# A change to a kernel

A Trainium2 kernel in raw Bass for eight cores. Each change is traced through the code before it is run; then its result is given, and at the end why.

## The inputs

From the reference program:

~~~python
kernel_name = 'mk_seq_postln_d1_jaxref_2048_bf9530'
def setup_inputs(seed: int = 0):
    np.random.seed(seed)
    _w = jnp.asarray
    def _L0_attn_setup():
        import jax, jax.numpy as jnp
        import numpy as np
        D_MODEL = 2048
        N_HEADS = 32
        N_KV_HEADS = 8
        HEAD_DIM = D_MODEL // N_HEADS
        ROPE_THETA = 10000.0
        def _build_rope_cache(seq_len, head_dim, theta):
            half = head_dim // 2
            inv_freq = 1.0 / theta ** (jnp.arange(half, dtype=jnp.float32) / half)
            pos = jnp.arange(seq_len, dtype=jnp.float32)
            freqs = jnp.outer(pos, inv_freq)
            return (jnp.cos(freqs), jnp.sin(freqs))
        def _apply_rope(x, cos, sin):
            x_even = x[..., ::2]
            x_odd = x[..., 1::2]
            c = cos[None, None]
            s = sin[None, None]
            rot_even = x_even * c - x_odd * s
            rot_odd = x_even * s + x_odd * c
            return jnp.stack((rot_even, rot_odd), axis=-1).reshape(x.shape)
        key = jax.random.key(seed)
        k0, k1, k2, k3, k4 = jax.random.split(key, 5)
        B, S = (2, 2048)
        scale = 0.02
        x = jax.random.normal(k0, (B, S, D_MODEL), dtype=jnp.float32)
        Wq = jax.random.normal(k1, (D_MODEL, N_HEADS * HEAD_DIM), dtype=jnp.float32) * scale
        Wk = jax.random.normal(k2, (D_MODEL, N_KV_HEADS * HEAD_DIM), dtype=jnp.float32) * scale
        Wv = jax.random.normal(k3, (D_MODEL, N_KV_HEADS * HEAD_DIM), dtype=jnp.float32) * scale
        Wo = jax.random.normal(k4, (D_MODEL, D_MODEL), dtype=jnp.float32) * scale
        return {'x': x, 'Wq': Wq, 'Wk': Wk, 'Wv': Wv, 'Wo': Wo}
    _L0_attn_in = _L0_attn_setup()
    def _L0_ffn_setup():
        import jax, jax.numpy as jnp
        import numpy as np
        DIM = 2048
        HID = 5632
        ZERO_POINT = 128.0
        def _qlinear(x, wq, scale):
            W = (wq.astype(jnp.float32) - ZERO_POINT) * scale[:, None]
            return jnp.einsum('bsd,hd->bsh', x, W)
        key = jax.random.key(seed)
        ks = jax.random.split(key, 7)
        B, S = (4, 2048)
        sg = jax.random.uniform(ks[1], (HID,)) * (0.02 / np.sqrt(DIM)) + 0.0001
        su = jax.random.uniform(ks[3], (HID,)) * (0.02 / np.sqrt(DIM)) + 0.0001
        sd = jax.random.uniform(ks[5], (DIM,)) * (0.02 / np.sqrt(HID)) + 0.0001
        return {'x': jax.random.normal(ks[0], (B, S, DIM), dtype=jnp.float32), 'wq_gate': jax.random.randint(ks[2], (HID, DIM), 0, 256, dtype=jnp.int32), 's_gate': sg, 'wq_up': jax.random.randint(ks[4], (HID, DIM), 0, 256, dtype=jnp.int32), 's_up': su, 'wq_down': jax.random.randint(ks[6], (DIM, HID), 0, 256, dtype=jnp.int32), 's_down': sd}
    _L0_ffn_in = _L0_ffn_setup()
    _d = {
        "L0_attn_x": _L0_attn_in["x"],
        "L0_attn_Wq": _L0_attn_in["Wq"],
        "L0_attn_Wk": _L0_attn_in["Wk"],
        "L0_attn_Wv": _L0_attn_in["Wv"],
        "L0_attn_Wo": _L0_attn_in["Wo"],
        "L0_ffn_wq_gate": _L0_ffn_in["wq_gate"],
        "L0_ffn_s_gate": _L0_ffn_in["s_gate"],
        "L0_ffn_wq_up": _L0_ffn_in["wq_up"],
        "L0_ffn_s_up": _L0_ffn_in["s_up"],
        "L0_ffn_wq_down": _L0_ffn_in["wq_down"],
        "L0_ffn_s_down": _L0_ffn_in["s_down"],
    }
    _x0 = _d["L0_attn_x"]
    _d["L0_attn_x"] = jax.random.normal(jax.random.fold_in(jax.random.key(seed), 1), (4, 2048, 2048), dtype=_x0.dtype)
    del _x0
    return _d
~~~

## The kernel

This version passes the check below. Parts that the changes do not touch are left out, as marked.

~~~python
import os
import numpy as np
import ml_dtypes
from contextlib import ExitStack
import concourse.bass as bass
import concourse.mybir as mybir
from concourse.bass_utils import run_bass_kernel_spmd
F32 = mybir.dt.float32
BF16 = mybir.dt.bfloat16
I32 = mybir.dt.int32
AF = mybir.ActivationFunctionType
ALU = mybir.AluOpType
B, S, D = 4, 2048, 2048
NHQ, NKV, HD = 32, 8, 64
HID = 5632
THETA = 10000.0
EPS = 1e-5
ND = D // 128
NH = HID // 128
NO = 1024
NT = 8
GRP = 11
NG = NH // GRP
EXPB = -24.0
KB = 1024
_EVEN = [h for h in range(NHQ) if (h // 4) % 2 == 0]
_ODD = [h for h in range(NHQ) if (h // 4) % 2 == 1]
SLOT_HEADS = []
# ... lines 29 to 31 left out
NP = NHQ // 2
UNITS = []
for _b, _us in ((0, [[(0, 0)], [(1, 0)], [(2, 1), (6, 3)], [(3, 1), (7, 3)], [(4, 2), (5, 2)]]),
                (1, [[(_k, 0)] for _k in range(10)] + [[(10, 1), (14, 3)], [(11, 1), (15, 3)],
                                                       [(12, 2), (13, 2)]])):
    for _us1 in _us:
        _segs, _o = [], 0
        for _kc, _lo in _us1:
            _segs.append((_kc, _lo, _o, 512 - 128 * _lo))
            _o += 512 - 128 * _lo
        UNITS.append((_b, _segs, _us1[0][0] // 2 >= 4 * _b))
NU = len(UNITS)
BLOCK = [range(0, 5), range(5, 18)]
MASKED = [u for u in range(NU) if UNITS[u][2]]
NM = len(MASKED)
R = 8
PV_AT = {0: (1, (13, 14)), 1: (1, (15, 16, 17)), 2: (0, (15, 16, 17)), 6: (0, (0, 1)), 7: (1, (0, 1, 2)),
         8: (0, (2, 3, 4)), 9: (1, (3, 4)), 11: (1, (5,)), 13: (0, (5, 6, 7, 8)), 14: (1, (6, 7, 8)),
         15: (1, (9, 10, 11, 12)), 16: (0, (9, 10, 11, 12, 13, 14))}
Q_AT = {0: (0, 3), 1: (3, 4), 2: (4, 5), 3: (5, 8), 4: (8, 12), 5: (12, 16), 6: (16, 19), 8: (19, 20),
        9: (20, 22), 10: (22, 25), 11: (25, 29), 12: (29, 32)}
Q_FIRST = (8, 11)
WO_AT = {4: (0, 4), 5: (4, 8), 6: (8, 11), 8: (11, 12), 9: (12, 14), 10: (14, 17), 11: (17, 21), 12: (21, 24),
         13: (24, 25), 14: (25, 26), 17: (26, 30)}
def _pv_order():
    order = []
    for p in range(NP + 1):
        for u in sorted(PV_AT):
            turn, units = PV_AT[u]
            pp = p - 1 if units[0] > u else p
            if 0 <= pp < NP:
                order += [(pp, w, turn) for w in units]
    return order
PV_ORDER = _pv_order()
PV_POS = {k: i for i, k in enumerate(PV_ORDER)}
PV_UNIT = {(p, u): 1 + max(PV_POS[p, u, k] for k in range(2)) for p in range(NP) for u in range(NU)}
PV_BLOCK = {(p, b): max(PV_UNIT[p, u] for u in BLOCK[b]) for p in range(NP) for b in range(2)}
PV_FIRST = {(p, b): min(PV_POS[p, u, k] for u in BLOCK[b] for k in range(2)) for p in range(NP) for b in range(2)}
SEQ = [(0, 0), (1, 0), (0, 1), (1, 1)] + [(c, th) for c in range(2, NH) for th in range(2)]
DONE = [max(q for q, s in enumerate(SEQ) if s[0] == c) + 1 for c in range(NH)]
WBANK = [6, 7, 0, 1, 2, 3, 4, 5]
def _own_positions(half):
    return np.concatenate([np.arange((2 * s + half) * 128, (2 * s + half + 1) * 128) for s in range(NT)])
def build_program():
    nc = bass.Bass("TRN2", target_bir_lowering=False)
    x_d = nc.dram_tensor("x", [4, 128, ND * 512], F32, kind="ExternalInput").ap()
    xt_d = nc.dram_tensor("xt", [NT, 128, D], F32, kind="ExternalInput").ap()
    wq_d = nc.dram_tensor("wq", [16, 128, 2048], F32, kind="ExternalInput").ap()
    wk_d = nc.dram_tensor("wk", [8, 128, 1024], F32, kind="ExternalInput").ap()
    wv_d = nc.dram_tensor("wv", [8, 128, 1024], F32, kind="ExternalInput").ap()
    wo_d = nc.dram_tensor("wo", [4, 128, ND * 512], F32, kind="ExternalInput").ap()
    wg_d = nc.dram_tensor("wg", [NH, 128, 2048], I32, kind="ExternalInput").ap()
    wu_d = nc.dram_tensor("wu", [NH, 128, 2048], I32, kind="ExternalInput").ap()
    wd_d = nc.dram_tensor("wd", [NH, 128, 2048], I32, kind="ExternalInput").ap()
    sg_d = nc.dram_tensor("sg", [128, NH], F32, kind="ExternalInput").ap()
    su_d = nc.dram_tensor("su", [128, NH], F32, kind="ExternalInput").ap()
    sd_d = nc.dram_tensor("sd", [128, D], F32, kind="ExternalInput").ap()
    id_d = nc.dram_tensor("ident", [128, 128], F32, kind="ExternalInput").ap()
    ck_d = nc.dram_tensor("ck", [128, S], F32, kind="ExternalInput").ap()
    sk_d = nc.dram_tensor("sk", [128, S], F32, kind="ExternalInput").ap()
    msk_d = nc.dram_tensor("msk", [128, 256], F32, kind="ExternalInput").ap()
    out_d = nc.dram_tensor("out", [NT, 128, D], F32, kind="ExternalOutput").ap()
    st = ExitStack()
    with st:
        arena = st.enter_context(nc.sbuf_tensor("arena", [128, 206 * KB], mybir.dt.uint8))
        base0 = 16512
        def at(name, off, cols, dt):
            return nc.alloc_sbuf_tensor_at(name, [128, cols], dt, offset=base0 + off)
        def sem(name):
            return st.enter_context(nc.semaphore(name))
# ... lines 102 to 112 left out
        A_ = 6 * KB
        Xf = at("Xf", A_, ND * S, BF16)
        X32 = at("X32", A_, NT * D, F32)
        T_ = A_ + 64 * KB
        Ck = at("Ck", T_, S, F32)
        Sk = at("Sk", T_ + 8 * KB, S, F32)
        K_ = T_ + 16 * KB
        kT = at("kT", K_, 4 * S, BF16)
        SdB = at("SdB", K_ + 8 * KB, D, F32)
        O_ = K_ + 16 * KB
        Wk = at("Wk", O_, ND * 512, BF16)
        Wv = at("Wv", O_ + 16 * KB, ND * 512, BF16)
        AoT = at("AoT", O_, 16 * NO, BF16)
        V_ = O_ + 32 * KB
        Vst = at("Vst", V_, 16 * 768, BF16)
        Xn = [at(f"Xn{i}", V_ + 16 * KB + i * 4 * KB, D, BF16) for i in range(2)]
        At = [at(f"At{i}", V_ + i * 2 * KB, NO, BF16) for i in range(GRP)]
        E_ = V_ + 24 * KB
        ExpT = at("ExpT", E_, R * 1024, BF16)
        Tmp = [at(f"Tmp{i}", E_ + 12 * KB + i * 2 * KB, 512, F32) for i in range(2)]
        L_ = E_ + 16 * KB
        Wq = [at(f"Wq{i}", L_ + (i + 1) * 4 * KB, 2048, BF16) for i in range(3)]
        qT = [at(f"qT{i}", L_ + 16 * KB + i * 2 * KB, NO, BF16) for i in range(2)]
        Sh = [at(f"Sh{i}", L_ + 20 * KB + i * 2 * KB, 512, F32) for i in range(2)]
        T1 = [at(f"T1{i}", L_ + 24 * KB + i * 2 * KB, 512, F32) for i in range(2)]
        Pc = [at(f"Pc{i}", L_ + i * 2 * KB, 512, F32) for i in range(2)]
        Tr = at("Tr", L_ + 28 * KB, 512, F32)
        RB = at("RB", L_ + 30 * KB, 512, F32)
        Xb = at("Xb", L_, ND * NO, BF16)
        Woa = [at(f"Woa{i}", o, 12 * 512, BF16) for i, o in enumerate((L_ + 4 * KB, K_, V_, E_))]
        Wob = [at(f"Wob{i}", o, 4 * 512, BF16)
               for i, o in enumerate((L_ + 24 * KB, K_ + 12 * KB, V_ + 12 * KB, E_ + 12 * KB))]
        Wg = [at(f"Wg{i}", o, 2048, BF16) for i, o in enumerate((T_, T_ + 8 * KB, K_))]
# ... lines 146 to 148 left out
        with ExitStack() as ps:
            Bk = [ps.enter_context(nc.psum_tensor(f"Bk{i}", [128, 512], F32)) for i in range(8)]
        with ExitStack() as ps:
            Ps = [ps.enter_context(nc.psum_tensor(f"Ps{i}", [128, 1024], F32)) for i in range(2)]
            Po = [ps.enter_context(nc.psum_tensor(f"Po{i}", [128, 512], F32)) for i in range(2)]
            Pq = [ps.enter_context(nc.psum_tensor(f"Pq{i}", [128, 512], F32)) for i in range(2)]
        with ExitStack() as ps:
            Pt = [ps.enter_context(nc.psum_tensor(f"Pt{i}", [128, 1024], BF16)) for i in range(8)]
        s_scal, s_const, s_sd = (sem(n) for n in ("scal", "const", "sd"))
# ... lines 158 to 162 left out
        s_wq = [sem(f"wq{i}") for i in range(3)]
        s_xt = [sem(f"xt{i}") for i in range(4)]
        s_wo = [sem(f"wo{i}") for i in range(4)]
        s_wob = [sem(f"wob{i}") for i in range(4)]
        s_wg = [sem(f"wg{i}") for i in range(3)]
        s_wu = [sem(f"wu{i}") for i in range(3)]
        s_wd = [sem(f"wd{i}") for i in range(GRP)]
        s_one, s_k, s_v, s_q, s_vcp, s_sh, s_t1, s_ss, s_rd = (
            sem(n) for n in ("one", "k", "v", "q", "vcp", "sh", "t1", "ss", "rd"))
        s_s, s_e, s_m, s_pv, s_qh, s_wh, s_po, s_nt, s_norm = (
            sem(n) for n in ("s", "e", "m", "pv", "qh", "wh", "po", "nt", "norm"))
        s_y, s_res, s_bn, s_ag, s_sq, s_rs, s_nb, s_xn, s_tp, s_xbv, s_xba, s_xf = (
            sem(n) for n in ("y", "res", "bn", "ag", "sq", "rs", "nb", "xn", "tp", "xbv", "xba", "xf"))
        s_dg, s_du, s_dd, s_g, s_u, s_silu, s_a, s_dn, s_tm, s_ev, s_o, s_oh, s_out = (
            sem(n) for n in ("dg", "du", "dd", "g", "u", "silu", "a", "dn", "tm", "ev", "o", "oh", "outs"))
        Xf3 = Xf[:].rearrange("p (d t) -> p d t", t=S)
        def pe_k(t, nb, j, dcs):
            for dc in dcs:
                mm = t.matmul(Bk[j][:], Wk[:, dc * 512 + j * 128: dc * 512 + (j + 1) * 128],
                              Xf[:, dc * S + nb * 512: dc * S + (nb + 1) * 512],
                              start=(dc == 0), stop=(dc == 15))
            return mm
        def pe_v(t, nb, tt, bank, dcs):
            for dc in dcs:
                mm = t.matmul(Bk[bank][:],
                              Xf[:, dc * S + nb * 512 + tt * 128: dc * S + nb * 512 + (tt + 1) * 128],
                              Wv[:, dc * 512:(dc + 1) * 512], start=(dc == 0), stop=(dc == 15))
            return mm
        def pe_q(t, p, b, out, dcs):
            for dc in dcs:
                rhs = Xf[:, dc * S + b * 1024: dc * S + (b + 1) * 1024].rearrange(
                    "p (s c) -> p s c", c=256)[:, :, 0:128]
                mm = t.matmul(out.rearrange("p (s c) -> p s c", c=128),
                              Wq[p % 3][:, dc * 128:(dc + 1) * 128], rhs,
                              start=(dc == 0), stop=(dc == 15))
            return mm
        def pe_kv(t):
            for pc in range(8):
# ... lines 201 to 208 left out
                for tt in range(4):
                    mm = pe_v(t, 0, tt, 4 + tt, dcs)
                    if pc == 7:
                        mm.then_inc(s_v, 1)
            for nb in (1, 2):
                for pc in range(4):
                    t.wait_ge(s_x[4 * (nb - 1) + pc], 16)
                    for tt in range(4):
                        if pc == 0:
                            t.wait_ge(s_vcp, 4 * (nb - 1) + tt + 1)
                        mm = pe_v(t, nb, tt, 4 + tt, range(4 * pc, 4 * pc + 4))
                        if pc == 3:
                            mm.then_inc(s_v, 1)
                for j in range(4):
                    t.wait_ge(s_t1, 4 * (nb - 1) + j + 1)
                    pe_k(t, nb, j, range(16)).then_inc(s_k, 1)
            for pc in range(4):
                t.wait_ge(s_x[8 + pc], 16)
            for j in range(4):
                t.wait_ge(s_t1, 8 + j + 1)
                pe_k(t, 3, j, range(16)).then_inc(s_k, 1)
            t.wait_ge(s_wq[0], 16)
            for b in range(2):
                t.wait_ge(s_vcp, 8 + b + 1)
                pe_q(t, 0, b, Bk[4 + b][:], range(16)).then_inc(s_q, 1)
            for tt in range(4):
                if tt < 2:
                    t.wait_ge(s_vcp, 8 + 2 + tt + 1)
                else:
                    t.wait_ge(s_t1, 16 + tt - 2 + 1)
                pe_v(t, 3, tt, (6, 7, 4, 5)[tt], range(16)).then_inc(s_v, 1)
        def act_kv(a):
            a.wait_ge(s_one, 1)
            for kc in range(16):
                bank = 4 + kc % 4 if kc < 12 else (6, 7, 4, 5)[kc - 12]
                a.wait_ge(s_v, kc + 1)
                src = Bk[bank][:].rearrange("p (g e c) -> p g e c", e=2, c=64)
                dst = Vst[:, kc * 768:(kc + 1) * 768].rearrange("p (g e c) -> p g e c", e=3, c=64)
                a.copy(dst[:, :, 0:3:2, :], src).then_inc(s_vcp, 1)
        def dve_rope_in(v, r, src, cos, w):
            if r >= 2:
                v.wait_ge(s_rd, r - 1)
            v.stream_shuffle(Sh[r % 2][:], src, [i ^ 1 for i in range(32)]).then_inc(s_sh, 1)
            v.tensor_tensor(T1[r % 2][:].rearrange("p (s c) -> p s c", c=w),
                            src.rearrange("p (s c) -> p s c", c=w), cos, ALU.mult).then_inc(s_t1, 1)
        def dve_rope_sin(v, r, sin, w):
            sh = Sh[r % 2][:].rearrange("p (s c) -> p s c", c=w)
            v.wait_ge(s_sh, r + 1)
            v.tensor_tensor(sh, sh, sin, ALU.mult).then_inc(s_ss, 1)
        def rope_add(eng, r, dst):
            eng.wait_ge(s_t1, r + 1)
            eng.wait_ge(s_ss, r + 1)
            eng.tensor_tensor(dst, T1[r % 2][:], Sh[r % 2][:], ALU.add).then_inc(s_rd, 1)
        def dve_q_in(v, p, b, src):
            v.wait_ge(s_q, 2 * p + b + 1)
            cos = Ck[:, b * 1024:(b + 1) * 1024].rearrange("p (s c) -> p s c", c=256)[:, :, 0:128]
            dve_rope_in(v, 16 + 2 * p + b, src, cos, 128)
        def dve_q_sin(v, p, b):
            sin = Sk[:, b * 1024:(b + 1) * 1024].rearrange("p (s c) -> p s c", c=256)[:, :, 0:128]
            dve_rope_sin(v, 16 + 2 * p + b, sin, 128)
        def q_add(eng, p, b):
            if p >= 2:
                eng.wait_ge(s_s, NU * (p - 1))
            rope_add(eng, 16 + 2 * p + b, qT[p % 2][:, b * 512:(b + 1) * 512])
        def dve_kv(v):
            v.memset(Vst[:].rearrange("p (k e c) -> p k e c", e=3, c=64)[:, :, 1:2, :],
                     1.0).then_inc(s_one, 1)
            for r in range(16):
                nb, j = r // 4, r % 4
                if j == 0:
                    v.wait_ge(s_tab[nb], 32)
                v.wait_ge(s_k, r + 1)
                cos = Ck[:, nb * 512:(nb + 1) * 512].rearrange("p (s c) -> p s c", c=512)
                sin = Sk[:, nb * 512:(nb + 1) * 512].rearrange("p (s c) -> p s c", c=512)
                dve_rope_in(v, r, Bk[j][:], cos, 512)
                dve_rope_sin(v, r, sin, 512)
                rope_add(v, r, kT[:, j * S + nb * 512: j * S + (nb + 1) * 512])
            for b in range(2):
                dve_q_in(v, 0, b, Bk[4 + b][:])
                dve_q_sin(v, 0, b)
                q_add(v, 0, b)
        def pe_scores(t, p, u):
            b, segs, masked = UNITS[u]
            n, gp = NU * p + u, p // 4
            if n >= 2:
                t.wait_ge(s_e, n - 1)
            if u == BLOCK[b][0]:
                t.wait_ge(s_rd, 16 + 2 * p + b + 1)
            for kc, lo, o, w in segs:
                for e in range(2):
                    mm = t.matmul(Ps[n % 2][:, e * 512 + o: e * 512 + o + w],
                                  kT[64 * e:64 * e + 64, gp * S + kc * 128: gp * S + (kc + 1) * 128],
                                  qT[p % 2][64 * e:64 * e + 64, b * 512 + lo * 128:(b + 1) * 512],
                                  start=True, stop=True)
            mm.then_inc(s_s, 1)
        def pe_pv(t, p, turn, units):
            gp = p // 4
            for u in units:
                b, segs, masked = UNITS[u]
                n, pos = NU * p + u, PV_POS[p, u, turn]
                if pos >= 1 and PV_ORDER[pos - 1][2] != turn:
                    t.wait_ge(s_pv, pos)
                if pos < PV_POS[p, u, 1 - turn]:
                    t.wait_ge(s_e, n + 1)
                    if masked:
                        t.wait_ge(s_m, NM * p + MASKED.index(u) + 1)
                if pos == PV_FIRST[p, b] and p + b >= 1:
                    t.wait_ge(s_po, 2 * (2 * p + b))
                for kc, lo, o, w in segs:
                    for r in range(2):
                        e = r ^ turn
                        rows = slice(64 * r, 64 * r + 64)
                        c = (n % R) * 1024 + e * 512 + o
                        v0 = kc * 768 + gp * 192 + 64 * e
                        mm = t.matmul(Po[e][:, lo * 128:512], Vst[rows, v0:v0 + 128], ExpT[rows, c:c + w],
                                      start=(pos == PV_FIRST[p, b]),
                                      stop=(pos + 1 == PV_BLOCK[p, b] and kc == segs[-1][0]))
                mm.then_inc(s_pv, 1)
        def pe_q_half(t, p, n):
            turn, dc = n // 16, n % 16
            for r in range(2):
                b = r ^ turn
                rows = slice(64 * r, 64 * r + 64)
                rhs = Xf[rows, dc * S + b * 1024: dc * S + (b + 1) * 1024].rearrange(
                    "p (s c) -> p s c", c=256)[:, :, 0:128]
                mm = t.matmul(Pq[b][:].rearrange("p (s c) -> p s c", c=128),
                              Wq[p % 3][rows, dc * 128:(dc + 1) * 128], rhs,
                              start=(n == 0), stop=(n == 31))
            return mm
        def pe_q_step(t, p, lo, hi):
            if lo == 0:
                t.wait_ge(s_wq[p % 3], 16 * (p // 3 + 1))
                if p >= 2:
                    t.wait_ge(s_t1, 16 + 2 * p)
            for n in range(lo, hi):
                if n == 16:
                    t.wait_ge(s_qh, p)
                mm = pe_q_half(t, p, n)
                if n == 15:
                    mm.then_inc(s_qh, 1)
                if n == 31:
                    mm.then_inc(s_q, 2)
        def pe_wo_half(t, n):
            turn, dc = n // 15, n % 15
            if n == 0:
                t.wait_ge(s_wo[0], 16)
                t.wait_ge(s_t1, 48)
                t.wait_ge(s_norm, 28)
            if n == 12:
                t.wait_ge(s_wob[0], 16)
            if n == 14:
                t.wait_ge(s_norm, 29)
            if n == 15:
                t.wait_ge(s_wh, 1)
            for r in range(2):
                tt = r ^ turn
                rows = slice(64 * r, 64 * r + 64)
                mm = t.matmul(Bk[WBANK[tt]][:], AoT[rows, dc * NO + tt * 128: dc * NO + (tt + 1) * 128],
                              wo_rows(0, dc)[rows, :], start=(n == 0), stop=False)
            if n % 15 == 14:
                mm.then_inc(s_wh, 1)
        def pe_attn(t):
            t.wait_ge(s_vcp, 16)
            for p in range(NP + 1):
                for u in range(NU):
                    if p < NP:
                        pe_scores(t, p, u)
                    if u in Q_FIRST and p < NP - 1:
                        pe_q_step(t, p + 1, *Q_AT[u])
                    if u in PV_AT:
                        turn, units = PV_AT[u]
                        pp = p - 1 if units[0] > u else p
                        if 0 <= pp < NP:
                            pe_pv(t, pp, turn, units)
                    if u in Q_AT and u not in Q_FIRST and p < NP - 1:
                        pe_q_step(t, p + 1, *Q_AT[u])
                    if u in WO_AT and p == NP - 1:
                        for n in range(*WO_AT[u]):
                            pe_wo_half(t, n)
        def act_attn(a):
            for p in range(NP):
                for u in range(NU):
                    n = NU * p + u
                    a.wait_ge(s_s, n + 1)
                    if n >= R:
                        a.wait_ge(s_pv, PV_UNIT[(n - R) // NU, (n - R) % NU])
                    a.activation(ExpT[:, (n % R) * 1024:(n % R + 1) * 1024], Ps[n % 2][:],
                                 AF.Exp, bias=np.float32(EXPB), scale=np.float32(0.125)).then_inc(s_e, 1)
        def dve_mask(v, p, u):
            b, segs, masked = UNITS[u]
            n = NU * p + u
            v.wait_ge(s_e, n + 1)
            parts = ExpT[:, (n % R) * 1024:(n % R + 1) * 1024].rearrange("p (e i c) -> p e i c", e=2, c=128)
            odd = [kc % 2 for kc, lo, o, w in segs]
            if len(segs) == 1:
                parts = parts[:, :, 0:1, :]
                m = Msk[:, odd[0] * 128:odd[0] * 128 + 128].unsqueeze(1).unsqueeze(1).to_broadcast([128, 2, 1, 128])
            elif odd[0] == odd[1]:
                parts = parts[:, :, 0:4:3, :]
                m = Msk[:, odd[0] * 128:odd[0] * 128 + 128].unsqueeze(1).unsqueeze(1).to_broadcast([128, 2, 2, 128])
            else:
                parts = parts[:, :, 0:3:2, :]
                m = Msk[:].rearrange("p (i c) -> p i c", c=128).unsqueeze(1).to_broadcast([128, 2, 2, 128])
            v.tensor_tensor(parts, parts, m, ALU.mult).then_inc(s_m, 1)
        def dve_release(v, p, b):
            it = 2 * p + b
            v.wait_ge(s_pv, PV_BLOCK[p, b])
            if it >= 1:
                v.wait_ge(s_norm, it)
            for e in range(2):
                v.tensor_copy(Pc[e][:], Po[e][:]).then_inc(s_po, 1)
        def dve_recip(v, p, b):
            it = 2 * p + b
            v.wait_ge(s_po, 2 * it + 2)
            v.transpose(Tr[0:64, :], Pc[0][64:128, :]).then_inc(s_nt, 1)
            v.transpose(Tr[64:128, :], Pc[1][0:64, :]).then_inc(s_nt, 1)
            v.wait_ge(s_nt, 4 * it + 2)
            v.reciprocal(R16[:], Tr[:].rearrange("p (j c) -> p j c", c=32)[:, :, 0:1]).then_inc(s_nt, 1)
            v.wait_ge(s_nt, 4 * it + 3)
            v.transpose(RB[:].rearrange("p (j c) -> p j c", c=32),
                        R16[:].unsqueeze(2).to_broadcast([128, 16, 32])).then_inc(s_nt, 1)
        def norm_mul(eng, p, b):
            it = 2 * p + b
            o = p * NO + b * 512
            eng.wait_ge(s_po, 2 * it + 2)
            eng.wait_ge(s_nt, 4 * it + 4)
            eng.tensor_tensor(AoT[0:64, o:o + 512], Pc[0][0:64, :], RB[0:64, :], ALU.mult)
            eng.tensor_tensor(AoT[64:128, o:o + 512], Pc[1][64:128, :], RB[64:128, :],
                              ALU.mult).then_inc(s_norm, 1)
        def dve_attn(v):
            v.wait_ge(s_const, 32)
            for p in range(NP):
                dve_mask(v, p, 0)
                dve_mask(v, p, 1)
                if p >= 1:
                    dve_release(v, p - 1, 1)
                    dve_recip(v, p - 1, 1)
                for u in range(2, 5):
                    dve_mask(v, p, u)
                dve_release(v, p, 0)
                dve_recip(v, p, 0)
                if p < NP - 1:
                    dve_q_in(v, p + 1, 0, Pq[0][:])
                dve_mask(v, p, 13)
                if p < NP - 1:
                    dve_q_sin(v, p + 1, 0)
                dve_mask(v, p, 14)
                if p < NP - 1:
                    dve_q_in(v, p + 1, 1, Pq[1][:])
                for u in range(15, 18):
                    dve_mask(v, p, u)
                if p < NP - 1:
                    dve_q_sin(v, p + 1, 1)
            dve_release(v, NP - 1, 1)
            dve_recip(v, NP - 1, 1)
            norm_mul(v, NP - 1, 1)
        def pool_attn(g):
            for p in range(NP):
                if p >= 1:
                    g.wait_ge(s_rd, 16 + 2 * p + 2)
                    norm_mul(g, p - 1, 1)
                if p < NP - 1:
                    g.wait_ge(s_q, 2 * (p + 2))
                    if p + 4 < NP:
                        g.dma_start(Wq[(p + 4) % 3][:], wq_d[p + 4]).then_inc(s_wq[(p + 4) % 3], 16)
                    if p == NP - 2:
                        g.dma_start(Woa[0][:], wo_d[0, :, 0:12 * 512]).then_inc(s_wo[0], 16)
                norm_mul(g, p, 0)
                if p < NP - 1:
                    g.wait_ge(s_norm, 2 * p + 1)
                    q_add(g, p + 1, 0)
                    q_add(g, p + 1, 1)
        def pe_tr(t, tt):
            t.wait_ge(s_xn, tt + 1)
            for hf in range(2):
                bank = WBANK[(tt - hf) % 8]
                if hf == 1 and tt == 0:
                    t.wait_ge(s_res, 24)
                if hf == 1 and tt >= 1:
                    t.wait_ge(s_xbv, tt)
                for i in range(8):
                    dc = 8 * hf + i
                    mm = t.transpose(Pt[bank][:, i * 128:(i + 1) * 128],
                                     Xn[tt % 2][:, dc * 128:(dc + 1) * 128], Ident[:])
                mm.then_inc(s_tp, 1)
        def wo_rows(fq, dc):
            return Woa[fq][:, dc * 512:(dc + 1) * 512] if dc < 12 else Wob[fq][:, (dc - 12) * 512:(dc - 11) * 512]
        def pe_wo_tile(t, fq, tt, dcs):
            for dc in dcs:
                mm = t.matmul(Bk[WBANK[tt]][:], AoT[:, dc * NO + tt * 128: dc * NO + (tt + 1) * 128],
                              wo_rows(fq, dc), start=(dc == 0), stop=(dc == 15))
            return mm
        def pe_wo(t):
            t.wait_ge(s_const, 32)
            for k in range(32):
                fq, tt = k // 8, k % 8
                if tt == 0:
                    t.wait_ge(s_wo[fq], 16)
                    t.wait_ge(s_wob[fq], 16)
                if k == 0:
                    t.wait_ge(s_norm, 31)
                    t.wait_ge(s_wh, 2)
                if k == 2:
                    t.wait_ge(s_e, NU * NP)
                if k == 4:
                    t.wait_ge(s_norm, 32)
                if fq >= 1:
                    t.wait_ge(s_res, k - 7)
                if k == 31:
                    t.wait_ge(s_xba, 1)
                pe_wo_tile(t, fq, tt, range(15 if k < 2 else 0, 16)).then_inc(s_y, 1)
                if fq == 3 and tt >= 2:
                    pe_tr(t, tt - 2)
        def act_wo(a):
# ... lines 523 to 537 left out
        def act_xb(a, tt):
            a.wait_ge(s_tp, 2 * tt + 2)
            a.copy(Xb[:].rearrange("p (d t) -> p d t", t=NO)[:, 8:16, tt * 128:(tt + 1) * 128],
                   Pt[WBANK[(tt - 1) % 8]][:].rearrange("p (d t) -> p d t", t=128)).then_inc(s_xba, 1)
        def dve_xb(v, tt):
            v.wait_ge(s_tp, 2 * tt + 1)
            v.tensor_copy(Xb[:].rearrange("p (d t) -> p d t", t=NO)[:, 0:8, tt * 128:(tt + 1) * 128],
                          Pt[WBANK[tt]][:].rearrange("p (d t) -> p d t", t=128)).then_inc(s_xbv, 1)
        def dve_stats(v, n, tt, fq):
            k = 32 * n + 4 * tt + fq
            v.bn_stats(Stat[:, (4 * tt + fq) * 6:(4 * tt + fq + 1) * 6],
                       X32[:, tt * D + fq * 512: tt * D + (fq + 1) * 512]).then_inc(s_bn, 1)
        def dve_mean(v, n, tt, count):
            v.wait_ge(s_bn, count)
            v.bn_aggr(Mv[:, 2 * tt:2 * tt + 2],
                      Stat[:, 24 * tt:24 * tt + 24]).then_inc(s_ag, 1)
        def dve_rstd(v, n, tt):
            v.wait_ge(s_sq, 8 * n + tt + 1)
            v.reciprocal(Rstd[:, tt:tt + 1], Sd1[:, tt:tt + 1]).then_inc(s_rs, 1)
            v.wait_ge(s_rs, 8 * n + tt + 1)
            v.scalar_tensor_tensor(Nb[:, tt:tt + 1], Mv[:, 2 * tt:2 * tt + 1], -1.0,
                                   Rstd[:, tt:tt + 1], ALU.mult, ALU.mult).then_inc(s_nb, 1)
        def dve_deq(v, w, s_w, n, s_done):
            v.wait_ge(s_w, 16 * n)
            v.tensor_scalar(w[:], w[:], -128.0, 0.0, ALU.add, ALU.add).then_inc(s_done, 1)
        def dve_deq_gu(v, c):
            dve_deq(v, Wg[c % 3], s_wg[c % 3], c // 3 + 1, s_dg)
            dve_deq(v, Wu[c % 3], s_wu[c % 3], c // 3 + 1, s_du)
        def dve_wo(v):
            for k in range(32):
# ... lines 568 to 571 left out
                v.wait_ge(s_y, k + 1)
                v.tensor_tensor(xs, Bk[WBANK[tt]][:], xs, ALU.add).then_inc(s_res, 1)
                v.wait_ge(s_res, k + 1)
                dve_stats(v, 0, tt, fq)
# ... lines 576 to 585 left out
        def pe_gu(t, q, w, s_done, s_free, out, s_sig):
            c, th = SEQ[q]
            t.wait_ge(s_done, c + 1)
            if q >= 2:
                t.wait_ge(s_free, q - 1)
            for dc in range(16):
                mm = t.matmul(out[:], w[:, dc * 128:(dc + 1) * 128],
                              Xb[:, dc * NO + th * 512: dc * NO + (th + 1) * 512],
                              start=(dc == 0), stop=(dc == 15))
            mm.then_inc(s_sig, 1)
# ... lines 596 to 642 left out
        def dve_ffn(v):
            v.wait_ge(s_scal, 32)
            for q, (c, th) in enumerate(SEQ):
# ... lines 646 to 652 left out
                v.scalar_tensor_tensor(At[c % GRP][:, th * 512:(th + 1) * 512], Bk[2 * (q % 2) + 1][:],
                                       Su[:, c:c + 1], Gs[q % 2][:], ALU.mult, ALU.mult).then_inc(s_a, 1)
                if q < 4:
                    for tt in (2 * q, 2 * q + 1):
                        v.wait_ge(s_xn, tt + 1)
                        xs = X32[:, tt * D:(tt + 1) * D]
                        v.tensor_scalar(xs, xs, Mv[:, 2 * tt:2 * tt + 1], Rstd[:, tt:tt + 1],
                                        ALU.subtract, ALU.mult).then_inc(s_xf, 1)
                if q == 1:
                    dve_deq(v, Wd[0], s_wd[0], 1, s_dd)
                    dve_deq_gu(v, 2)
                if q == 3:
                    dve_deq(v, Wd[1], s_wd[1], 1, s_dd)
                if c >= 2 and th == 0:
                    dve_deq(v, Wd[c % GRP], s_wd[c % GRP], g + 1, s_dd)
                    if c < NH - 1:
# ... lines 669 to 675 left out
                for i in range(32):
# ... lines 677 to 681 left out
                    v.tensor_tensor(Tmp[k % 2][:], Bk[4 + k % 4][:], SdB[:, fq * 512:(fq + 1) * 512],
                                    ALU.mult).then_inc(s_tm, 1)
                    v.wait_ge(s_tm, k + 1)
                    v.tensor_tensor(xs, xs, Tmp[k % 2][:], ALU.add).then_inc(s_ev, 1)
                    if last:
                        v.wait_ge(s_ev, k + 1)
                        dve_stats(v, 1, tt, fq)
                        if fq == 3:
                            dve_mean(v, 1, tt, 32 + i + 1)
                        if fq == 0 and tt >= 1:
                            dve_rstd(v, 1, tt - 1)
            tt = NT - 1
            dve_rstd(v, 1, tt)
            xs = X32[:, tt * D:tt * D + D // 2]
            v.tensor_scalar(xs, xs, Mv[:, 2 * tt:2 * tt + 1], Rstd[:, tt:tt + 1],
                            ALU.subtract, ALU.mult).then_inc(s_oh, 1)
        block = st.enter_context(nc.Block())
        @block.tensor
        def _(t):
            pe_kv(t)
            pe_attn(t)
            pe_wo(t)
            pe_ffn(t)
        @block.scalar
        def _(a):
            act_kv(a)
            act_attn(a)
            act_wo(a)
            act_ffn(a)
        @block.vector
        def _(v):
            dve_kv(v)
            dve_attn(v)
            dve_wo(v)
            dve_ffn(v)
        @block.gpsimd
        def _(g):
            for pc in range(8):
# ... lines 720 to 723 left out
                g.dma_start(Wv[:, pc * 1024:(pc + 1) * 1024], wv_d[pc]).then_inc(s_wv[pc], 16)
            for nb in range(1, 4):
                for pc in range(4):
                    g.dma_start(Xf3[:, 4 * pc:4 * pc + 4, nb * 512:(nb + 1) * 512],
                                x_d[nb, :, pc * 2048:(pc + 1) * 2048].rearrange("p (d t) -> p d t", t=512)
                                ).then_inc(s_x[4 * (nb - 1) + pc], 16)
            g.dma_start(Msk[:], msk_d).then_inc(s_const, 16)
            g.dma_start(Ident[:], id_d).then_inc(s_const, 16)
            for p in range(4):
                if p == 3:
                    g.wait_ge(s_q, 2)
                g.dma_start(Wq[p % 3][:], wq_d[p]).then_inc(s_wq[p % 3], 16)
            pool_attn(g)
            g.wait_ge(s_rd, 48)
            g.dma_start(Wob[0][:], wo_d[0, :, 12 * 512:]).then_inc(s_wob[0], 16)
            g.wait_ge(s_s, NU * NP)
            g.dma_start(Woa[1][:], wo_d[1, :, 0:12 * 512]).then_inc(s_wo[1], 16)
            g.dma_start(Wob[1][:], wo_d[1, :, 12 * 512:]).then_inc(s_wob[1], 16)
            g.wait_ge(s_pv, len(PV_ORDER))
            for fq in (2, 3):
                g.dma_start(Woa[fq][:], wo_d[fq, :, 0:12 * 512]).then_inc(s_wo[fq], 16)
                g.dma_start(Wob[fq][:], wo_d[fq, :, 12 * 512:]).then_inc(s_wob[fq], 16)
            for c in range(3):
                if c == 0:
                    g.wait_ge(s_rd, 48)
                elif c == 2:
                    g.wait_ge(s_y, 16)
# ... lines 751 to 753 left out
            for c in range(NH):
# ... lines 755 to 759 left out
                n = c + 2
                if c >= 1 and n < NH:
                    g.dma_start(Wg[n % 3][:], wg_d[n]).then_inc(s_wg[n % 3], 16)
                    g.dma_start(Wu[n % 3][:], wu_d[n]).then_inc(s_wu[n % 3], 16)
        @block.sync
        def _(sy):
            for nb in range(4):
                if nb == 0:
                    sy.wait_ge(s_x0[6], 16)
                if nb == 1:
                    sy.wait_ge(s_x[3], 16)
                cs = slice(nb * 512, (nb + 1) * 512)
                sy.dma_start(Ck[:, cs], ck_d[:, cs]).then_inc(s_tab[nb], 16)
                sy.dma_start(Sk[:, cs], sk_d[:, cs]).then_inc(s_tab[nb], 16)
            for dst, src in ((Sg, sg_d), (Su, su_d)):
                sy.dma_start(dst[:], src).then_inc(s_scal, 16)
            sy.wait_ge(s_q, 32)
            sy.wait_ge(s_wo[0], 16)
            for fq in range(4):
                sy.dma_start(X32[:].rearrange("p (t d) -> p t d", d=D)[:, :, fq * 512:(fq + 1) * 512],
# ... lines 780 to 793 left out
def _place(out, core, o):
    out[core // 2, _own_positions(core % 2), :] = np.asarray(o, np.float32).reshape(NO, D)
def _rope_tables(positions):
    half = 32
    inv = (1.0 / THETA ** (np.arange(half, dtype=np.float32) / half)).astype(np.float32)
    pos = np.asarray(positions, dtype=np.float32)
    fr = np.outer(inv, pos).astype(np.float32)
    c = np.cos(fr).astype(np.float32)
    s = np.sin(fr).astype(np.float32)
    C = np.repeat(c, 2, axis=0)
    Sm = np.stack([-s, s], 1).reshape(64, -1)
    return np.ascontiguousarray(np.tile(C, (2, 1))), np.ascontiguousarray(np.tile(Sm, (2, 1)))
_PROG_CACHE = {}
def kernel(L0_attn_x, L0_attn_Wq, L0_attn_Wk, L0_attn_Wv, L0_attn_Wo,
           L0_ffn_wq_gate, L0_ffn_s_gate, L0_ffn_wq_up, L0_ffn_s_up,
           L0_ffn_wq_down, L0_ffn_s_down):
    x = np.asarray(L0_attn_x, np.float32)
    Wq = np.asarray(L0_attn_Wq, np.float32)
    Wk = np.asarray(L0_attn_Wk, np.float32)
    Wv = np.asarray(L0_attn_Wv, np.float32)
# ... lines 814 to 821 left out
    consts = {
        "wq": np.ascontiguousarray(
            Wq[:, perm].reshape(16, 128, 16, 128).transpose(2, 1, 0, 3).reshape(16, 128, 2048)),
        "wk": np.ascontiguousarray(Wk.reshape(8, 2, 128, 512).transpose(0, 2, 1, 3).reshape(8, 128, 1024)),
        "wv": np.ascontiguousarray(Wv.reshape(8, 2, 128, 512).transpose(0, 2, 1, 3).reshape(8, 128, 1024)),
# ... lines 827 to 833 left out
        "sd": np.ascontiguousarray(np.tile(s_d[None, :], (128, 1))),
# ... lines 835 to 838 left out
    for core in range(8):
# ... lines 840 to 857 left out
    for core in range(8):
# ... lines 859 to 861 left out
~~~

## The check

Each version is built for the chip and then run in the instruction-level simulator with its race detector on. The run must end, and the outputs must be finite and agree with the reference within bounds. A version can fail by a data race, a semaphore race, a deadlock, NaN or inf, wrong values, a read of memory that it has not written, or a refusal by the build. The simulator fills memory that was never written with NaN and refuses most reads of bytes that still belong to an earlier tile. The race detector takes semaphore waits and drains, with what follows from them, as order. Queue order serves between TensorE's matmuls and transposes, except in the row-tile case below; on another engine it does not order a compute instruction's write after an earlier compute instruction's read, whatever the distance. It also counts as data races, when nothing orders them, two engines on one PSUM bank and 32-partition quadrant, reads included; two matmuls from different row tiles of one tiling mode into one bank and quadrant; and two Pool instructions in which different Q7 cores both read or both write the same 16 partitions, the cores being counted from each operand's start partition. A wait on an engine's compute instruction covers its earlier compute instructions. Most reads of SBUF or PSUM bytes last written under another tensor's name are refused, padding included.

## Change 1, to the kernel above

~~~diff
--- before.py
+++ after.py
@@ -45,12 +45,11 @@
 MASKED = [u for u in range(NU) if UNITS[u][2]]
 NM = len(MASKED)
 R = 8
-PV_AT = {0: (1, (13, 14)), 1: (1, (15, 16, 17)), 2: (0, (15, 16, 17)), 6: (0, (0, 1)), 7: (1, (0, 1, 2)),
-         8: (0, (2, 3, 4)), 9: (1, (3, 4)), 11: (1, (5,)), 13: (0, (5, 6, 7, 8)), 14: (1, (6, 7, 8)),
-         15: (1, (9, 10, 11, 12)), 16: (0, (9, 10, 11, 12, 13, 14))}
-Q_AT = {0: (0, 3), 1: (3, 4), 2: (4, 5), 3: (5, 8), 4: (8, 12), 5: (12, 16), 6: (16, 19), 8: (19, 20),
-        9: (20, 22), 10: (22, 25), 11: (25, 29), 12: (29, 32)}
-Q_FIRST = (8, 11)
+PV_AT = {0: (1, (13, 14, 15)), 2: (0, (15, 16)), 3: (1, (16, 17)), 4: (0, (17,)), 6: (0, (0, 1)),
+         7: (1, (0, 1, 2, 3)), 9: (0, (2, 3, 4)), 10: (1, (4,)), 12: (1, (5,)), 13: (0, (5, 6, 7, 8)),
+         14: (1, (6, 7, 8, 9)), 15: (1, (10, 11, 12)), 16: (0, (9, 10, 11, 12, 13, 14))}
+Q_AT = {0: (0, 2), 1: (2, 6), 2: (6, 8), 3: (8, 9), 4: (9, 13), 5: (13, 16), 6: (16, 18), 7: (18, 19),
+        8: (19, 22), 9: (22, 23), 10: (23, 25), 11: (25, 30), 12: (30, 32)}
 WO_AT = {4: (0, 4), 5: (4, 8), 6: (8, 11), 8: (11, 12), 9: (12, 14), 10: (14, 17), 11: (17, 21), 12: (21, 24),
          13: (24, 25), 14: (25, 26), 17: (26, 30)}
 def _pv_order():
@@ -255,21 +254,20 @@
             sh = Sh[r % 2][:].rearrange("p (s c) -> p s c", c=w)
             v.wait_ge(s_sh, r + 1)
             v.tensor_tensor(sh, sh, sin, ALU.mult).then_inc(s_ss, 1)
-        def rope_add(eng, r, dst):
-            eng.wait_ge(s_t1, r + 1)
-            eng.wait_ge(s_ss, r + 1)
-            eng.tensor_tensor(dst, T1[r % 2][:], Sh[r % 2][:], ALU.add).then_inc(s_rd, 1)
+        def dve_rope_add(v, r, dst):
+            v.wait_ge(s_t1, r + 1)
+            v.wait_ge(s_ss, r + 1)
+            v.tensor_tensor(dst, T1[r % 2][:], Sh[r % 2][:], ALU.add).then_inc(s_rd, 1)
         def dve_q_in(v, p, b, src):
             v.wait_ge(s_q, 2 * p + b + 1)
             cos = Ck[:, b * 1024:(b + 1) * 1024].rearrange("p (s c) -> p s c", c=256)[:, :, 0:128]
             dve_rope_in(v, 16 + 2 * p + b, src, cos, 128)
-        def dve_q_sin(v, p, b):
+        def dve_q_out(v, p, b):
             sin = Sk[:, b * 1024:(b + 1) * 1024].rearrange("p (s c) -> p s c", c=256)[:, :, 0:128]
             dve_rope_sin(v, 16 + 2 * p + b, sin, 128)
-        def q_add(eng, p, b):
             if p >= 2:
-                eng.wait_ge(s_s, NU * (p - 1))
-            rope_add(eng, 16 + 2 * p + b, qT[p % 2][:, b * 512:(b + 1) * 512])
+                v.wait_ge(s_s, NU * (p - 1))
+            dve_rope_add(v, 16 + 2 * p + b, qT[p % 2][:, b * 512:(b + 1) * 512])
         def dve_kv(v):
             v.memset(Vst[:].rearrange("p (k e c) -> p k e c", e=3, c=64)[:, :, 1:2, :],
                      1.0).then_inc(s_one, 1)
@@ -282,11 +280,10 @@
                 sin = Sk[:, nb * 512:(nb + 1) * 512].rearrange("p (s c) -> p s c", c=512)
                 dve_rope_in(v, r, Bk[j][:], cos, 512)
                 dve_rope_sin(v, r, sin, 512)
-                rope_add(v, r, kT[:, j * S + nb * 512: j * S + (nb + 1) * 512])
+                dve_rope_add(v, r, kT[:, j * S + nb * 512: j * S + (nb + 1) * 512])
             for b in range(2):
                 dve_q_in(v, 0, b, Bk[4 + b][:])
-                dve_q_sin(v, 0, b)
-                q_add(v, 0, b)
+                dve_q_out(v, 0, b)
         def pe_scores(t, p, u):
             b, segs, masked = UNITS[u]
             n, gp = NU * p + u, p // 4
@@ -373,14 +370,12 @@
                 for u in range(NU):
                     if p < NP:
                         pe_scores(t, p, u)
-                    if u in Q_FIRST and p < NP - 1:
-                        pe_q_step(t, p + 1, *Q_AT[u])
                     if u in PV_AT:
                         turn, units = PV_AT[u]
                         pp = p - 1 if units[0] > u else p
                         if 0 <= pp < NP:
                             pe_pv(t, pp, turn, units)
-                    if u in Q_AT and u not in Q_FIRST and p < NP - 1:
+                    if u in Q_AT and p < NP - 1:
                         pe_q_step(t, p + 1, *Q_AT[u])
                     if u in WO_AT and p == NP - 1:
                         for n in range(*WO_AT[u]):
@@ -394,10 +389,10 @@
                         a.wait_ge(s_pv, PV_UNIT[(n - R) // NU, (n - R) % NU])
                     a.activation(ExpT[:, (n % R) * 1024:(n % R + 1) * 1024], Ps[n % 2][:],
                                  AF.Exp, bias=np.float32(EXPB), scale=np.float32(0.125)).then_inc(s_e, 1)
-        def dve_mask(v, p, u):
+        def pool_mask(g, p, u):
             b, segs, masked = UNITS[u]
             n = NU * p + u
-            v.wait_ge(s_e, n + 1)
+            g.wait_ge(s_e, n + 1)
             parts = ExpT[:, (n % R) * 1024:(n % R + 1) * 1024].rearrange("p (e i c) -> p e i c", e=2, c=128)
             odd = [kc % 2 for kc, lo, o, w in segs]
             if len(segs) == 1:
@@ -409,12 +404,10 @@
             else:
                 parts = parts[:, :, 0:3:2, :]
                 m = Msk[:].rearrange("p (i c) -> p i c", c=128).unsqueeze(1).to_broadcast([128, 2, 2, 128])
-            v.tensor_tensor(parts, parts, m, ALU.mult).then_inc(s_m, 1)
+            g.tensor_tensor(parts, parts, m, ALU.mult).then_inc(s_m, 1)
         def dve_release(v, p, b):
             it = 2 * p + b
             v.wait_ge(s_pv, PV_BLOCK[p, b])
-            if it >= 1:
-                v.wait_ge(s_norm, it)
             for e in range(2):
                 v.tensor_copy(Pc[e][:], Po[e][:]).then_inc(s_po, 1)
         def dve_recip(v, p, b):
@@ -427,57 +420,46 @@
             v.wait_ge(s_nt, 4 * it + 3)
             v.transpose(RB[:].rearrange("p (j c) -> p j c", c=32),
                         R16[:].unsqueeze(2).to_broadcast([128, 16, 32])).then_inc(s_nt, 1)
-        def norm_mul(eng, p, b):
+        def dve_norm(v, p, b):
             it = 2 * p + b
             o = p * NO + b * 512
-            eng.wait_ge(s_po, 2 * it + 2)
-            eng.wait_ge(s_nt, 4 * it + 4)
-            eng.tensor_tensor(AoT[0:64, o:o + 512], Pc[0][0:64, :], RB[0:64, :], ALU.mult)
-            eng.tensor_tensor(AoT[64:128, o:o + 512], Pc[1][64:128, :], RB[64:128, :],
-                              ALU.mult).then_inc(s_norm, 1)
+            dve_recip(v, p, b)
+            v.wait_ge(s_nt, 4 * it + 4)
+            v.tensor_tensor(AoT[0:64, o:o + 512], Pc[0][0:64, :], RB[0:64, :], ALU.mult)
+            v.tensor_tensor(AoT[64:128, o:o + 512], Pc[1][64:128, :], RB[64:128, :],
+                            ALU.mult).then_inc(s_norm, 1)
         def dve_attn(v):
-            v.wait_ge(s_const, 32)
             for p in range(NP):
-                dve_mask(v, p, 0)
-                dve_mask(v, p, 1)
                 if p >= 1:
                     dve_release(v, p - 1, 1)
-                    dve_recip(v, p - 1, 1)
+                    dve_norm(v, p - 1, 1)
+                dve_release(v, p, 0)
+                if p < NP - 1:
+                    for b in range(2):
+                        dve_q_in(v, p + 1, b, Pq[b][:])
+                    for b in range(2):
+                        dve_q_out(v, p + 1, b)
+                dve_norm(v, p, 0)
+            dve_release(v, NP - 1, 1)
+            dve_norm(v, NP - 1, 1)
+        def pool_attn(g):
+            g.wait_ge(s_const, 32)
+            for p in range(NP):
+                for u in range(2):
+                    pool_mask(g, p, u)
+                if p == NP - 1:
+                    g.wait_ge(s_rd, 48)
+                    g.dma_start(Wob[0][:], wo_d[0, :, 12 * 512:]).then_inc(s_wob[0], 16)
                 for u in range(2, 5):
-                    dve_mask(v, p, u)
-                dve_release(v, p, 0)
-                dve_recip(v, p, 0)
-                if p < NP - 1:
-                    dve_q_in(v, p + 1, 0, Pq[0][:])
-                dve_mask(v, p, 13)
-                if p < NP - 1:
-                    dve_q_sin(v, p + 1, 0)
-                dve_mask(v, p, 14)
-                if p < NP - 1:
-                    dve_q_in(v, p + 1, 1, Pq[1][:])
-                for u in range(15, 18):
-                    dve_mask(v, p, u)
-                if p < NP - 1:
-                    dve_q_sin(v, p + 1, 1)
-            dve_release(v, NP - 1, 1)
-            dve_recip(v, NP - 1, 1)
-            norm_mul(v, NP - 1, 1)
-        def pool_attn(g):
-            for p in range(NP):
-                if p >= 1:
-                    g.wait_ge(s_rd, 16 + 2 * p + 2)
-                    norm_mul(g, p - 1, 1)
+                    pool_mask(g, p, u)
                 if p < NP - 1:
                     g.wait_ge(s_q, 2 * (p + 2))
-                    if p + 4 < NP:
-                        g.dma_start(Wq[(p + 4) % 3][:], wq_d[p + 4]).then_inc(s_wq[(p + 4) % 3], 16)
-                    if p == NP - 2:
-                        g.dma_start(Woa[0][:], wo_d[0, :, 0:12 * 512]).then_inc(s_wo[0], 16)
-                norm_mul(g, p, 0)
-                if p < NP - 1:
-                    g.wait_ge(s_norm, 2 * p + 1)
-                    q_add(g, p + 1, 0)
-                    q_add(g, p + 1, 1)
+                if p + 4 < NP:
+                    g.dma_start(Wq[(p + 4) % 3][:], wq_d[p + 4]).then_inc(s_wq[(p + 4) % 3], 16)
+                if p == NP - 2:
+                    g.dma_start(Woa[0][:], wo_d[0, :, 0:12 * 512]).then_inc(s_wo[0], 16)
+                for u in range(13, 18):
+                    pool_mask(g, p, u)
         def pe_tr(t, tt):
             t.wait_ge(s_xn, tt + 1)
             for hf in range(2):
@@ -734,8 +716,6 @@
                     g.wait_ge(s_q, 2)
                 g.dma_start(Wq[p % 3][:], wq_d[p]).then_inc(s_wq[p % 3], 16)
             pool_attn(g)
-            g.wait_ge(s_rd, 48)
-            g.dma_start(Wob[0][:], wo_d[0, :, 12 * 512:]).then_inc(s_wob[0], 16)
             g.wait_ge(s_s, NU * NP)
             g.dma_start(Woa[1][:], wo_d[1, :, 0:12 * 512]).then_inc(s_wo[1], 16)
             g.dma_start(Wob[1][:], wo_d[1, :, 12 * 512:]).then_inc(s_wob[1], 16)
~~~

### Trace

1. The hunks, in diff order.
   - `PV_AT`, `Q_AT`: new placement of PV units and Q halves; `Q_FIRST` goes.
   - `rope_add`, `dve_q_sin` and `q_add` become `dve_rope_add` and `dve_q_out`, all on VectorE (`Sh`, `T1`, `qT`, `s_rd`).
   - `dve_kv`: calls renamed.
   - `pe_attn`: Q halves always come after PV.
   - `dve_mask` becomes `pool_mask` (`ExpT`, `Msk`, `s_m`).
   - `dve_release`: the wait `v.wait_ge(s_norm, it)` is removed (`Pc`).
   - `norm_mul` becomes `dve_norm`, on VectorE (`Pc`, `RB`, `AoT`, `s_norm`).
   - `dve_attn`, `pool_attn`: reordered; the `Wob[0]` load moves into the Pool loop at `p == NP - 1`.

2. `PV_AT` coverage. Turn 1 gets 0-3, 4, 5, 6-9, 10-12, 13-15, 16-17. Turn 0 gets 0-1, 2-4, 5-8, 9-14, 15-16, 17. Each unit appears once per turn, so `PV_ORDER` has 16*18*2 = 576 entries. Does a change of turn let two row tiles meet in one `Po` bank? `if pos >= 1 and PV_ORDER[pos - 1][2] != turn: t.wait_ge(s_pv, pos)` is computed from the new order and closes that.

3. Can the new order deadlock through the 8 `ExpT` slots? Exp of unit 13 needs both turns of unit 5: turn 1 at u=12 and turn 0 at u=13. `pe_scores` for u=15 is the first to need exp 13, and it follows u=13. Exp 17 needs unit 9, which is finished at u=16; scores(p+1, 1) is the first to need exp 17. In the next pair, exp 5 needs unit 15 (u=0 and 2), exp 7 needs unit 17 (u=3 and 4), exp 10 needs unit 2 (u=7 and 9), and exp 12 needs unit 4 (u=9 and 10). All come before the scores that depend on them. `Po` for (p,0) starts at u=6, after the last PV of p-1 at u=4. (p,1) starts at u=12, after block 0 ends at u=10. No cycle appears.

4. `Q_AT` runs 0-2, 2-6, 6-8, 8-9, 9-13, 13-16, 16-18, 18-19, 19-22, 22-23, 23-25, 25-30, 30-32: contiguous, 32 halves. The turn changes at n=16, at u=6, under `t.wait_ge(s_qh, p)`. Reuse of `Pq` is held by `t.wait_ge(s_t1, 16 + 2 * p)`. For p+1 = 2 that is 20, which means both cosine multiplies of pair 1 are done; each shuffle is an earlier VectorE instruction.

5. RoPE on VectorE. `dve_rope_in` waits for `s_rd >= r - 1` before reusing `Sh[r % 2]` and `T1[r % 2]`. With both `dve_q_in` first, r=18 needs 17 and r=19 needs 18, both already met from the preceding pair. The sum waits on `s_t1` and `s_ss`. The `qT` overwrite waits on `s_s >= NU * (p - 1)`, so scores of p-2 are complete.

6. `pool_mask` multiplies SBUF by SBUF, so the Trainium skill's rule that GpSimd cannot touch PSUM is kept. Masked units are 0-4 and 13-17, issued in that order, so `s_m` still counts `NM * p + index + 1`. Every operand starts at partition 0, so each Q7 core stays on its own 16 partitions. The next exp into the slot waits on `s_pv`, and that PV waited on `s_m`. Pool's `s_q` wait sits between unit 4 and unit 13; PE finishes Q at u=12 without needing mask 13 of that pair.

7. DMA moves. `Wq[(p + 4) % 3]` is the slot of pair p+1, and `s_q >= 2 * (p + 2)` shows its matmuls done. `Wob[0]` at `L_ + 24 KB` covers the 4 KB of `T1`; `s_rd >= 48` means all 48 sums have read it. `Woa[0]` loads after `s_q >= 32`. PE needs `s_wob[0]` at n=12, at u=9 of the last pair, after Pool can issue it.

8. `dve_norm` within itself. The `Tr`, `R16` and `RB` writes follow earlier VectorE reads. `dve_recip` begins with `v.wait_ge(s_po, 2 * it + 2)`, a wait on VectorE's own later release copies, which covers all VectorE instructions before them. Reads of `RB` by the preceding norm are therefore ordered. The inputs of each norm multiply start in the same quadrant (0 or 64).

9. `Pc` across iterations. Norm 0, (0,0), ends with `AoT[64:128, ...]` reading `Pc[1][64:128, :]`, after a multiply that reads `Pc[0][0:64, :]`. The next VectorE instruction is in `dve_release(v, 0, 1)`: `v.tensor_copy(Pc[e][:], Po[e][:])`. Its only wait is now `v.wait_ge(s_pv, PV_BLOCK[p, b])`. Does that wait carry norm 0 indirectly?

10. PE up to `PV_BLOCK[0, 1]` (u=4 of p=1) has waited on these VectorE signals: `s_po >= 2` for the first PV of block (0,1), which is release 0; and `s_rd >= 19` for scores (1,0). The sums of pair 1 come from `dve_q_out`, which `dve_attn` issues before `dve_norm(v, 0, 0)`. The `s_t1` waits lie earlier still. The `s_e` and `s_m` waits lead back to ACT and Pool, neither of which waits on `s_norm` or `s_nt`. VectorE's own last wait, `s_nt >= 4`, covers the transposes but precedes the two multiplies. Nothing covers the multiplies' reads.

11. The same in a middle trip: p=5 runs `dve_norm(v, 4, 1)` and then `dve_release(v, 5, 0)`. PV of (5,0) waited on `s_po >= 20`, which is release (4,1), before that norm. The last trip, release (15,1) after norm (15,0), waits on PV of (15,1), whose `s_po >= 62` names release (15,0). `s_norm` is waited on in the Wo path: `pe_wo_half` asks for 28 and 29, too early for norm (15,0), and `pe_wo` asks for 31 only later.

12. Does VectorE queue order close it? The stated check does not let queue order on an engine other than TensorE order a write after an earlier read. The Trainium skill's VectorE page describes a DRAIN between operations as a start-to-start gap, not a visibility fence; it does not turn queue order into a wait. In the kernel above, `v.wait_ge(s_norm, it)` made this edge, and the diff removes it without another.

13. Remaining place: `AoT` overlays `Wk` and `Wv`, but release 0 follows PV, which follows the K and V matmuls in PE order. Parts of `act_wo`, `dve_wo` and `dve_ffn` are left out and do not bear on `Pc` during attention.

14. Ranking: the schedule shows no cycle, and masks, Q and weight loads are closed by their waits. The `Pc` write in release 1 after the reads in norm 0 has no semaphore edge, on any schedule, from the first pair onward. The forecast is a data race on `Pc[0]` and `Pc[1]`, between the norm multiplies and the next release copies.

Verdict before the run: it fails with a data race (chance of passing: 8 in 100).

### Result

The version failed with a data race.

~~~text
RaceCondition: Single-core race (core 0)
WRITE(Pc0_90) without proper synchronization with prior op READ(Pc0_90) which is DVE instruction #88, but this WRITE is only synchronized with DVE instructions through #87.
Prior Instruction I-11921 : DVE TensorTensor out=[dt.bfloat16@AoT_63_set:[[16384, 64], [1, 512]]] in=[dt.float32@Pc0_90_set:[[512, 64], [1, 512]], dt.float32@RB_93_set:[[512, 64], [1, 512]]] op=AluOpType.mult 
Current Instruction I-11924 : DVE TensorCopy out=[dt.float32@Pc0_90_set:[[512, 128], [1, 512]]] in=[dt.float32@Po0_set:[[512, 128], [1, 512]]]  update:S[po]++1
~~~

## Trying a fix

Step 9 found it: instruction I-11921, DVE #88, reads `Pc0` in the `AoT[0:64]` multiply, and I-11924 is the `Pc[0]` copy of the next release, ordered only through #87. The repair must order each release after the preceding norm; `s_norm` already counts those.

~~~diff
--- before.py
+++ after.py
@@ -409,4 +409,6 @@
             it = 2 * p + b
             v.wait_ge(s_pv, PV_BLOCK[p, b])
+            if it >= 1:
+                v.wait_ge(s_norm, it)
             for e in range(2):
                 v.tensor_copy(Pc[e][:], Po[e][:]).then_inc(s_po, 1)
~~~

Before release `it`, VectorE has already issued norms 0 to `it - 1`, so `s_norm` can reach `it` without anything later and no cycle is added. The increment sits on the second multiply and covers the first and the transposes, so both `Pc` tiles are free. The remaining risk is another race in the new schedule that this one hid, but the slot, `Po`, `Pq`, RoPE and weight counts recount as closed. Chance of passing: 92 in 100.

The patched version passed the check.

The pass confirms in the simulator that the missing order was the fault and that no second one lay behind it; the patched version was not run on a chip. The patch cures the fault with a completion wait. It takes back the change's removal of that wait, so a release can no longer overlap the preceding norm; the rest of the change stays. The printed code shows no other place to mend.

## Why change 1 failed

The stated check decides the case: on an engine other than TensorE, queue order does not order a write after an earlier read. Before the change, `v.wait_ge(s_norm, it)` protected `Pc`, with most norms on Pool. Whether the unordered write does harm on a chip was not run and is not settled here.

The trace in hindsight. Steps 9 and 10 decided it and hold: the release had lost its `s_norm` wait, and the search through `s_po`, `s_rd`, `s_t1` and `s_nt` found no substitute. Recounted and correct are the 576 PV entries, `s_t1` 20, `s_po` 20 and 62, and `s_norm` 31 for norm (15,0). The patched version's pass bears out, for the simulator, what steps 2 to 8 closed: slot deadlock, Q order, RoPE buffers, Pool masks, the weight loads and `RB` reuse. Nothing decisive rested on left-out lines.

To carry over. When work moves onto the engine that later rewrites its inputs, and a wait goes with it, check each buffer that this engine reads and then rewrites. Under this check, on an engine other than TensorE, the rewrite needs a wait that covers the last reader, directly or through other waits, or an explicit drain of that engine after the last reader, and not just a wait for the producer of the new data.
